# A change to a kernel

A Trainium2 kernel in Tile for eight cores. Each change is traced through the code before it is run; then its result is given, and at the end why.

## The reference

~~~python
import numpy as np
import jax
import jax.numpy as jnp
def _softmax(x, axis=-1):
    return jax.nn.softmax(x, axis=axis)
def _gelu(x):
    return jax.nn.gelu(x, approximate=True)
def _silu(x):
    return jax.nn.silu(x)
def _sigmoid(x):
    return jax.nn.sigmoid(x)
def _layernorm(x, axis=-1, eps=1e-05):
    m = jnp.mean(x, axis=axis, keepdims=True)
    v = jnp.var(x, axis=axis, keepdims=True)
    return (x - m) / jnp.sqrt(v + eps)
def _scatter_add(tgt, idx, src, axis=0):
    return tgt.at[idx].add(src)
def _segment_sum(src, seg, n):
    return jax.ops.segment_sum(src, seg, n)
kernel_name = 'mk_conv_seq_d1_conv_nchw256_r2_31b3e3'
def setup_float32(seed: int=0):
    np.random.seed(seed)
    _w = jnp.asarray
    def _rec_inputs():
        import jax
        import jax.numpy as jnp
        _gk = jax.random.key(0)
        x = 7.22e-05 + 1 * jax.random.normal(jax.random.fold_in(_gk, 1), (8, 128, 32, 32), jnp.float32)
        return x
    x = _rec_inputs()
    def _L0_conv_setup():
        import jax, jax.numpy as jnp
        import numpy as np
        BN_EPS = 1e-05
        key = jax.random.key(0)
        ks = jax.random.split(key, 8)
        B, C, H, W = (8, 128, 32, 32)
        Ci = 64
        s_in = 1.0 / np.sqrt(C)
        s_int = 1.0 / np.sqrt(Ci)
        return {'x': jax.random.normal(ks[0], (B, C, H, W), jnp.float32), 'w_g': jax.random.normal(ks[1], (Ci, C), jnp.float32) * s_in, 'b_g': jnp.zeros((Ci,), jnp.float32), 'w_theta': jax.random.normal(ks[2], (Ci, C), jnp.float32) * s_in, 'b_theta': jnp.zeros((Ci,), jnp.float32), 'w_phi': jax.random.normal(ks[3], (Ci, C), jnp.float32) * s_in, 'b_phi': jnp.zeros((Ci,), jnp.float32), 'w_out': jax.random.normal(ks[4], (C, Ci), jnp.float32) * s_int, 'b_out': jnp.zeros((C,), jnp.float32), 'bn_gamma': jnp.ones((C,), jnp.float32), 'bn_beta': jnp.zeros((C,), jnp.float32), 'bn_mean': jnp.zeros((C,), jnp.float32), 'bn_var': jnp.ones((C,), jnp.float32)}
    _L0_conv_all = _L0_conv_setup()
    _L0_conv_in = {k: v for k, v in _L0_conv_all.items() if k in ('w_g', 'b_g', 'w_theta', 'b_theta', 'w_phi', 'b_phi', 'w_out', 'b_out', 'bn_gamma', 'bn_beta', 'bn_mean', 'bn_var')}
    del _L0_conv_all
    return {'x': x, 'L0_conv_w_g': _L0_conv_in['w_g'], 'L0_conv_b_g': _L0_conv_in['b_g'], 'L0_conv_w_theta': _L0_conv_in['w_theta'], 'L0_conv_b_theta': _L0_conv_in['b_theta'], 'L0_conv_w_phi': _L0_conv_in['w_phi'], 'L0_conv_b_phi': _L0_conv_in['b_phi'], 'L0_conv_w_out': _L0_conv_in['w_out'], 'L0_conv_b_out': _L0_conv_in['b_out'], 'L0_conv_bn_gamma': _L0_conv_in['bn_gamma'], 'L0_conv_bn_beta': _L0_conv_in['bn_beta'], 'L0_conv_bn_mean': _L0_conv_in['bn_mean'], 'L0_conv_bn_var': _L0_conv_in['bn_var']}
def reference_float32(x, L0_conv_w_g, L0_conv_b_g, L0_conv_w_theta, L0_conv_b_theta, L0_conv_w_phi, L0_conv_b_phi, L0_conv_w_out, L0_conv_b_out, L0_conv_bn_gamma, L0_conv_bn_beta, L0_conv_bn_mean, L0_conv_bn_var):
    import jax
    import jax.numpy as jnp
    def _L0_conv_ref(x, w_g, b_g, w_theta, b_theta, w_phi, b_phi, w_out, b_out, bn_gamma, bn_beta, bn_mean, bn_var):
        import jax, jax.numpy as jnp
        import numpy as np
        BN_EPS = 1e-05
        B, C, H, W = x.shape
        Ci = w_g.shape[0]
        N = H * W
        g = (jnp.einsum('bchw,oc->bhwo', x, w_g) + b_g).reshape(B, N, Ci)
        theta = (jnp.einsum('bchw,oc->bhwo', x, w_theta) + b_theta).reshape(B, N, Ci)
        phi = (jnp.einsum('bchw,oc->bohw', x, w_phi) + b_phi[:, None, None]).reshape(B, Ci, N)
        att = jax.nn.softmax(jnp.einsum('bnc,bcm->bnm', theta, phi), axis=-1)
        y = jnp.einsum('bnm,bmc->bnc', att, g).reshape(B, H, W, Ci)
        out = jnp.einsum('bhwc,oc->bohw', y, w_out) + b_out[:, None, None]
        inv = bn_gamma / jnp.sqrt(bn_var + BN_EPS)
        out = out * inv[:, None, None] + (bn_beta - bn_mean * inv)[:, None, None]
        return x + out
    def _gn(v, G=32, eps=1e-05):
        B_, C_, H_, W_ = v.shape
        g = v.reshape(B_, G, C_ // G, H_, W_)
        m = jnp.mean(g, axis=(2, 3, 4), keepdims=True)
        s = jnp.var(g, axis=(2, 3, 4), keepdims=True)
        return ((g - m) / jnp.sqrt(s + eps)).reshape(v.shape)
    def _ln_c(v, eps=1e-06):
        m = jnp.mean(v, axis=1, keepdims=True)
        s = jnp.var(v, axis=1, keepdims=True)
        return (v - m) / jnp.sqrt(s + eps)
    def _ln_t(v, eps=1e-05):
        m = jnp.mean(v, axis=-1, keepdims=True)
        s = jnp.var(v, axis=-1, keepdims=True)
        return (v - m) / jnp.sqrt(s + eps)
    def _to_tokens(v):
        B_, C_, H_, W_ = v.shape
        return v.reshape(B_, C_, H_ * W_).transpose(0, 2, 1)
    def _from_tokens(t, like):
        B_, C_, H_, W_ = like.shape
        return t.transpose(0, 2, 1).reshape(B_, C_, H_, W_)
    x = _L0_conv_ref(x, L0_conv_w_g, L0_conv_b_g, L0_conv_w_theta, L0_conv_b_theta, L0_conv_w_phi, L0_conv_b_phi, L0_conv_w_out, L0_conv_b_out, L0_conv_bn_gamma, L0_conv_bn_beta, L0_conv_bn_mean, L0_conv_bn_var)
    return x
_drawn_inputs = setup_float32
def setup_float32(seed=0):
    import zlib
    import numpy as np
    out = dict(_drawn_inputs(seed))
    spreads = {'L0_conv_b_g': (0.0, 0.1),
     'L0_conv_b_theta': (0.0, 0.1),
     'L0_conv_b_phi': (0.0, 0.1),
     'L0_conv_b_out': (0.0, 0.1),
     'L0_conv_bn_gamma': (1.0, 0.2),
     'L0_conv_bn_beta': (0.0, 0.1),
     'L0_conv_bn_mean': (0.0, 0.1),
     'L0_conv_bn_var': (1.0, 0.2)}
    factors = {}
    for name, (base, spread) in spreads.items():
        noise = np.random.default_rng([zlib.crc32(name.encode()), seed]).standard_normal(out[name].shape)
        drawn = base * np.exp(spread * noise) if base else spread * noise
        out[name] = jnp.asarray(drawn.astype(out[name].dtype))
    for name, factor in factors.items():
        out[name] = (out[name] * factor).astype(out[name].dtype)
    return out
def setup_inputs():
    return {k: jnp.asarray(v).astype(jnp.bfloat16) for k, v in setup_float32(0).items()}
def reference(**inputs):
    out = reference_float32(**{k: v.astype(jnp.float32) for k, v in inputs.items()})
    return jax.tree.map(lambda v: v.astype(jnp.bfloat16), out)
~~~

## The kernel

This version passes the check below.

~~~python
import concourse.bass as bass
import concourse.tile as tile
from concourse import masks, mybir
from concourse.libnrt import get_dma_mask_from_physical, logical_to_physical_core_id
from concourse.libnrt import CoreAddress
F32 = mybir.dt.float32
BF16 = mybir.dt.bfloat16
ACT = mybir.ActivationFunctionType
ALU = mybir.AluOpType
ET = mybir.EngineType
N = 1024
NB = 8
PIECES = [(0, 256), (256, 256), (512, 256), (768, 256)]
SHIFT = 44.0
R_LO, R_HI = 2.0 ** -60, 2.0 ** 90
def input_shard_spec():
    return {"x": (("core_a", "core_b", "hbm"), None, None, None)}
def _rank0_route(arm):
    base = arm.logical - arm.logical % 8
    me = arm.pa.phys
    phys = logical_to_physical_core_id(base % 128, arm.node_id_4)
    dst = CoreAddress.from_physical(phys)
    return dict(pid=dst.pnc, routing_id=dst.rid, dma_engine_mask=get_dma_mask_from_physical(me, phys))
def kernel(tc, ins, outs):
    nc = tc.nc
    out = outs[0]
    p = "L0_conv_"
    col = lambda name: ins[p + name][:].rearrange("(p o) -> p o", o=1)
    with (
        tc.sbuf_pool(name="const", bufs=1) as cp,
        tc.sbuf_pool(name="work", bufs=2) as wp,
        tc.psum_pool(name="ps", bufs=2) as pp,
    ):
        wth = cp.tile([64, 128], BF16, name="wth")
        wph = cp.tile([64, 128], BF16, name="wph")
        wg = cp.tile([64, 128], BF16, name="wg")
        wout = cp.tile([128, 64], BF16, name="wout")
        x = cp.tile([128, N], BF16, name="x")
        bth = cp.tile([64, 1], BF16, name="bth")
        bg = cp.tile([64, 1], BF16, name="bg")
        vecs = {k: cp.tile([128, 1], BF16, name="v_" + k) for k in ("b_out", "bn_gamma", "bn_beta", "bn_mean", "bn_var")}
        xin = ins["x"][0].rearrange("c h w -> c (h w)")
        nc.sync.dma_start(out=wth[:], in_=ins[p + "w_theta"][:, :])
        nc.sync.dma_start(out=wph[:], in_=ins[p + "w_phi"][:, :])
        for lo, hi in ((0, 128), (128, 512), (512, N)):
            nc.sync.dma_start(out=x[:, lo:hi], in_=xin[:, lo:hi])
        nc.sync.dma_start(out=wout[:], in_=ins[p + "w_out"][:, :])
        nc.gpsimd.dma_start(out=bth[:], in_=col("b_theta"))
        nc.gpsimd.dma_start(out=wg[:], in_=ins[p + "w_g"][:, :])
        for k in ("bn_var", "bn_gamma", "bn_mean", "b_out", "bn_beta"):
            nc.sync.dma_start(out=vecs[k][:], in_=col(k))
        nc.sync.dma_start(out=bg[:], in_=col("b_g"))
        warm = cp.tile([128, 512], BF16, name="warm")
        nc.vector.memset(warm[:], 0.0)
        ident = cp.tile([128, 128], BF16, name="ident")
        masks.make_identity(nc, ident[:])
        half = cp.tile([128, 1], F32, name="half")
        nc.gpsimd.memset(half[:], -0.5)
        gp = cp.tile([128, NB, 129], BF16, name="gp")
        nc.gpsimd.memset(gp[:, :, 128:129], 1.0)
        every = [cp.tile([128, NB, w], BF16, name=f"every{i}") for i, (lo, w) in enumerate(PIECES)]
        mine = [cp.tile([128, w], BF16, name=f"mine{i}") for i, (lo, w) in enumerate(PIECES)]
        inv = cp.tile([128, 1], F32, name="inv")
        e0 = cp.tile([128, 1], F32, name="e0")
        e = cp.tile([128, 1], F32, name="e")
        xe = cp.tile([128, N], F32, name="xe")
        a = cp.tile([128, 128], BF16, name="a")
        u = cp.tile([128, 1], F32, name="u")
        t = cp.tile([128, N], BF16, name="t")
        wosT = cp.tile([64, 128], BF16, name="wosT")
        g2 = cp.tile([128, 128], BF16, name="g2")
        rall = cp.tile([128, NB], F32, name="rall")
        okw = cp.tile([128, NB], F32, name="okw")
        okp = cp.tile([128, 1], BF16, name="okp")
        cnt = cp.tile([1, 1], F32, name="cnt")
        cnts = cp.tile([1, NB, 1], F32, name="cnts")
        total = cp.tile([1, 1], mybir.dt.int32, name="total")
        prs = {}
        zs = {}
        zns = {}
        def heat(name, *widths):
            d = pp.tile([128, max(widths)], F32, name=f"heat_{name}", tag="st")
            for w in widths:
                nc.tensor.matmul(d[:, 0:w], warm[:, 0:128], warm[:, 0:w], start=True, stop=True)
        def t_mm(lo, hi, tag):
            t_ps = pp.tile([128, hi - lo], F32, name=f"t_ps{lo}", tag=tag)
            nc.tensor.matmul(t_ps[:], a[:], x[:, lo:hi], start=True, stop=True)
            return t_ps
        def t_add(t_ps, lo, hi):
            nc.vector.tensor_scalar(t[:, lo:hi], t_ps[:], u[:], None, ALU.add)
        def score_mm(i, s, lo, hi, base=0):
            for m in range(lo, hi):
                nc.tensor.matmul(s[:, m - base, :], x[:, m * 128:(m + 1) * 128], t[:, i * 128:(i + 1) * 128], start=True, stop=True)
        def new_scores(i):
            prs[i] = wp.tile([128, NB, 128], BF16, name=f"p{i}", tag="p", bufs=3)
            return pp.tile([128, NB, 128], F32, name=f"s{i}", tag="st")
        def expo(i, s):
            nc.scalar.activation(prs[i][:], s[:], ACT.Exp, bias=-SHIFT)
        def scores(i):
            s = new_scores(i)
            score_mm(i, s, 0, NB)
            expo(i, s)
        def value_mm(i, lo, hi):
            if lo == 0:
                zs[i] = pp.tile([128, 129], F32, name=f"z{i}", tag="z")
            for m in range(lo, hi):
                nc.tensor.matmul(zs[i][:], prs[i][:, m, :], gp[:, m, :], start=(m == 0), stop=(m == NB - 1))
        def normalise(i):
            r = rall[:, i:i + 1]
            nc.vector.reciprocal(r, zs[i][:, 128:129])
            zns[i] = wp.tile([128, 128], BF16, name=f"zn{i}", tag="zn")
            nc.vector.tensor_scalar(zns[i][:], zs[i][:, 0:128], r, None, ALU.mult)
        def finish(i):
            o = pp.tile([128, 128], F32, name=f"o{i}", tag="ot")
            nc.tensor.matmul(o[:], zns[i][:], ident[:], start=True, stop=True)
            lo = i * 128
            k = max(j for j, (l, w) in enumerate(PIECES) if l <= lo)
            off = lo - PIECES[k][0]
            nc.vector.scalar_tensor_tensor(mine[k][:, off:off + 128], o[:], inv[:], xe[:, lo:lo + 128], ALU.mult, ALU.add)
        with tc.manual_schedule(engines={ET.PE, ET.Activation, ET.DVE}):
            heat("load", *([512] * 5))
            a_ps = pp.tile([128, 128], F32, name="a_ps", tag="ot")
            nc.tensor.matmul(a_ps[:], wth[:], wph[:], start=True, stop=True)
            nc.vector.tensor_copy(a[:], a_ps[:])
            heat("fold", 512)
            t0 = pp.tile([128, 128], F32, name="t0", tag="ot")
            nc.tensor.matmul(t0[:], a[:], x[:, 0:128], start=True, stop=False)
            heat("bias", 128)
            nc.tensor.matmul(t0[:], wph[:], bth[:].to_broadcast([64, 128]), start=False, stop=True)
            nc.vector.tensor_copy(t[:, 0:128], t0[:])
            u_ps = pp.tile([128, 1], F32, name="u_ps", tag="ot")
            nc.tensor.matmul(u_ps[:], wph[:], bth[:], start=True, stop=True)
            nc.vector.tensor_copy(u[:], u_ps[:])
            t1 = t_mm(128, 256, "st")
            t_add(t1, 128, 256)
            t2 = t_mm(256, 512, "st")
            prs[0] = wp.tile([128, NB, 128], BF16, name="p0", tag="p", bufs=3)
            s0 = [pp.tile([128, 4, 128], F32, name=f"s0_{h}", tag="z") for h in range(2)]
            score_mm(0, s0[0], 0, 4)
            nc.scalar.activation(prs[0][:, 0:4, :], s0[0][:], ACT.Exp, bias=-SHIFT)
            wosT_ps = pp.tile([64, 128], BF16, name="wosT_ps", tag="ot")
            nc.tensor.transpose(wosT_ps[:], wout[:], ident[:])
            nc.vector.tensor_copy(wosT[:], wosT_ps[:])
            score_mm(0, s0[1], 4, NB, 4)
            nc.scalar.activation(prs[0][:, 4:NB, :], s0[1][:], ACT.Exp, bias=-SHIFT)
            s1 = new_scores(1)
            score_mm(1, s1, 0, 4)
            g2_ps = pp.tile([128, 128], F32, name="g2_ps", tag="ot")
            nc.tensor.matmul(g2_ps[:], wg[:], wosT[:], start=True, stop=True)
            nc.vector.tensor_copy(g2[:], g2_ps[:])
            t_add(t2, 256, 512)
            score_mm(1, s1, 4, NB)
            expo(1, s1)
            for h in range(2):
                g_ps = pp.tile([128, 4, 128], F32, name=f"g_ps{h}", tag="z")
                for k in range(4):
                    m = 4 * h + k
                    nc.tensor.matmul(g_ps[:, k, :], x[:, m * 128:(m + 1) * 128], g2[:], start=True, stop=True)
                nc.vector.tensor_copy(gp[:, 4 * h:4 * h + 4, 0:128], g_ps[:])
            scores(2)
            t3 = t_mm(512, 1024, "ot")
            t_add(t3, 512, 1024)
            e_ps = pp.tile([128, 1], F32, name="e_ps", tag="ot")
            nc.tensor.matmul(e_ps[:], wosT[:], bg[:], start=True, stop=True)
            nc.vector.tensor_copy(e0[:], e_ps[:])
            nc.gpsimd.tensor_scalar(inv[:], vecs["bn_var"][:], 1e-5, None, ALU.add)
            nc.gpsimd.tensor_tensor(inv[:], inv[:], half[:], ALU.pow)
            nc.gpsimd.tensor_tensor(inv[:], inv[:], vecs["bn_gamma"][:], ALU.mult)
            nc.gpsimd.tensor_tensor(e[:], vecs["b_out"][:], vecs["bn_mean"][:], ALU.subtract)
            nc.gpsimd.tensor_tensor(e[:], e[:], e0[:], ALU.add)
            nc.gpsimd.tensor_tensor(e[:], e[:], inv[:], ALU.mult)
            nc.gpsimd.tensor_tensor(e[:], e[:], vecs["bn_beta"][:], ALU.add)
            value_mm(0, 0, 4)
            scores(3)
            value_mm(0, 4, NB)
            for i in range(NB):
                if i > 0:
                    if 1 < i < NB - 2:
                        scores(i + 2)
                    value_mm(i, 0, NB)
                if i < NB - 1:
                    normalise(i)
                if i < 4:
                    lo = i * 256
                    nc.vector.tensor_scalar(xe[:, lo:lo + 256], x[:, lo:lo + 256], e[:], None, ALU.add)
                if 0 < i < NB - 2:
                    finish(i - 1)
            finish(NB - 3)
            normalise(NB - 1)
            finish(NB - 2)
            finish(NB - 1)
            nc.vector.tensor_scalar(okw[:], rall[:], R_LO, None, ALU.is_ge)
            nc.vector.scalar_tensor_tensor(okw[:], rall[:], R_HI, okw[:], ALU.is_le, ALU.mult)
            with nc.allow_low_precision(reason="holds only 0 and 1"):
                nc.vector.tensor_reduce(okp[:], okw[:], mybir.AxisListType.X, ALU.min)
            cnt_ps = pp.tile([1, 1], F32, name="cnt_ps", tag="z")
            nc.tensor.matmul(cnt_ps[:], okp[:], gp[:, 0, 128:129], start=True, stop=True)
            nc.vector.tensor_copy(cnt[:], cnt_ps[:])
        groups = [list(range(8))]
        flat = out.rearrange("b c h w -> c b (h w)")
        with tc.collective(replica_groups=groups, shared_outs=[ev[:] for ev in every] + [cnts[:]], sems=len(PIECES) + 1) as cc:
            for arm in tc.SwitchCoreId([ET.Pool, ET.SP], n=128):
                rank = arm.logical % 8
                route = _rank0_route(arm)
                for k, (lo, w) in enumerate(PIECES):
                    for h in range(0, w if rank else 0, 128):
                        cc.remote_dma(every[k][:, rank, h:h + 128], mine[k][:, h:h + 128], remote_sem=cc.sems[k], **route)
                if rank == 0:
                    cc.wait_entry_barrier(synchronizes=[])
                    inc = 0
                    for r in range(1, 8):
                        src = logical_to_physical_core_id((arm.logical - rank + r) % 128, arm.node_id_4)
                        inc += get_dma_mask_from_physical(src, arm.pa.phys).bit_count()
                    for k, (lo, w) in enumerate(PIECES):
                        cc.wait_inc(cc.sems[k], inc * (w // 128), acquire=[every[k][:]])
                        nc.sync.dma_start(out=flat[:, 0, lo:lo + w], in_=mine[k][:])
                        nc.sync.dma_start(out=flat[:, 1:NB, lo:lo + w], in_=every[k][:, 1:NB, :])
            got = cc.remote_dma_broadcast_einops(cnts[:], cnt[:], remote_sem=cc.sems[-1], repeat="R p f -> S p R f")
            cc.wait_inc(cc.sems[-1], got, acquire=[cnts[:]])
        with nc.allow_low_precision(reason="holds only whole numbers up to 1024"):
            nc.vector.tensor_reduce(total[:], cnts[:].rearrange("p r f -> p (r f)"), mybir.AxisListType.X, ALU.add)
        good = nc.values_load(total[:], skip_runtime_bounds_check_because="only compared with a constant")
        with tc.If(good < 128 * NB, preferred_fallthrough_block=False):
            mx = cp.tile([128, NB], F32, name="mx")
            minef = cp.tile([128, N], BF16, name="minef")
            everyf = cp.tile([128, NB, N], BF16, name="everyf")
            for i in range(NB):
                lo = i * 128
                s = pp.tile([128, N], F32, name=f"fs{i}", tag="st")
                for h in range(0, N, 512):
                    nc.tensor.matmul(s[:, h:h + 512], t[:, lo:lo + 128], x[:, h:h + 512], start=True, stop=True)
                nc.vector.tensor_reduce(mx[:, i:i + 1], s[:], mybir.AxisListType.X, ALU.max, negate=True)
                pf = wp.tile([128, N], BF16, name=f"fp{i}", tag="p", bufs=3)
                nc.scalar.activation(pf[:], s[:], ACT.Exp, bias=mx[:, i:i + 1])
                pt_ps = pp.tile([128, NB, 128], BF16, name=f"fpt_ps{i}", tag="ot")
                for m in range(NB):
                    nc.tensor.transpose(pt_ps[:, m, :], pf[:, m * 128:(m + 1) * 128], ident[:])
                pt = wp.tile([128, NB, 128], BF16, name=f"fpt{i}", tag="fpt")
                nc.vector.tensor_copy(pt[:], pt_ps[:])
                z = pp.tile([128, 129], F32, name=f"fz{i}", tag="z")
                for m in range(NB):
                    nc.tensor.matmul(z[:], pt[:, m, :], gp[:, m, :], start=(m == 0), stop=(m == NB - 1))
                nc.vector.reciprocal(rall[:, i:i + 1], z[:, 128:129])
                zn = wp.tile([128, 128], BF16, name=f"fzn{i}", tag="zn")
                nc.vector.tensor_scalar(zn[:], z[:, 0:128], rall[:, i:i + 1], None, ALU.mult)
                o = pp.tile([128, 128], F32, name=f"fo{i}", tag="z")
                nc.tensor.matmul(o[:], zn[:], ident[:], start=True, stop=True)
                nc.vector.scalar_tensor_tensor(minef[:, lo:lo + 128], o[:], inv[:], xe[:, lo:lo + 128], ALU.mult, ALU.add)
            with tc.collective(replica_groups=groups, shared_outs=[everyf[:]], sems=1) as cf:
                inc = cf.remote_dma_broadcast_einops(everyf[:], minef[:], remote_sem=cf.sems[0], repeat="R p f -> S p R f")
                cf.wait_inc(cf.sems[0], inc, acquire=[everyf[:]])
            nc.sync.dma_start(out=flat[:, :, :], in_=everyf[:])
~~~

## The check

Each version is built for the chip and then run in the instruction-level simulator with its race detector on. The run must end, and the outputs must be finite and agree with the reference within bounds. A version can fail by a data race, a semaphore race, a deadlock, NaN or inf, wrong values, a read of memory that it has not written, or a refusal by the build. The simulator fills memory that was never written with NaN and refuses most reads of bytes that still belong to an earlier tile. Tile gives a tile its slot at its first write; tiles of one tag take their slots in the order in which the code first writes them, while other ready work may be reordered; a deadlock over slots is found when the kernel is built.

## Change 1, to the kernel above

~~~diff
--- before.py
+++ after.py
@@ -11,7 +11,7 @@
 N = 1024
 NB = 8
 PIECES = [(0, 256), (256, 256), (512, 256), (768, 256)]
-SHIFT = 44.0
+SHIFT = 60.0
 R_LO, R_HI = 2.0 ** -60, 2.0 ** 90
 def input_shard_spec():
     return {"x": (("core_a", "core_b", "hbm"), None, None, None)}
~~~

### Trace

1. The diff has one hunk. `SHIFT = 44.0` becomes `SHIFT = 60.0`. The constant is read only as `bias=-SHIFT` in `expo(i, s)` and in the two half-block activations of block 0. It reaches `prs[i]` (tag "p"), then `zs[i]` in PSUM, `rall`, the test against `R_LO, R_HI`, and `cnt`. No shape, slot, bank, semaphore or index changes.

2. Is the operand legal? Each of these three activations is an `nc.scalar.activation` with `ACT.Exp, bias=-SHIFT`, in `expo(i, s)` for instance `nc.scalar.activation(prs[i][:], s[:], ACT.Exp, bias=-SHIFT)`. A float -60.0 stands where -44.0 stood, and the Trainium skill's ScalarE page says that scale and bias may be immediates or per-partition pointers, applied in one fp32 multiply-add. -60 is exact in fp32, so the operand keeps its form.

3. How large are the scores? Channels of `x` are unit normal and the weights carry 1/sqrt(128), so each of the 64 components of theta and phi has variance near 1. A score is a sum of 64 products, with standard deviation about 8 overall. By row the deviation runs roughly from 5 to 12. Over 1024 columns a row maximum is therefore about 15 for the quietest rows and 40 to 50 for the loudest. The bias of spread 0.1 moves this little. The phi bias is left out, which adds only a per-row constant that softmax removes.

4. Can exp overflow or become inf? The largest argument is about 50 - 60 = -10, against about 6 at the old shift. Overflow moves further away.

5. Can the terms that matter underflow? bf16 has fp32's exponent range, with smallest normal 2^-126, about e^-87.3. A term survives as a normal when s is at least -27.3. In a quiet row with maximum 15, a term at s = -27 weighs e^-42 of the leading one, so losing it changes nothing at bf16 precision. Its leading term is e^-45, about 2^-65. That closes for quiet rows; loud rows sit higher.

6. Can the denominator become 0, making `nc.vector.reciprocal(r, zs[i][:, 128:129])` inf? Column 128 of `gp` is 1.0 from `nc.gpsimd.memset(gp[:, :, 128:129], 1.0)`, so z's last column is the sum of exponentials. The log-sum-exp of 1024 scores centred near 0 is at least about ln 1024 = 6.9. Thus the sum is at least e^-53.1, about 2^-77, and a realistic quiet row gives e^-42. The reciprocal is at most 2^77, finite in fp32. Numerators of a few times e^-42 in fp32 PSUM are also normal, and `zs[i][:, 0:128]` times `r` returns to order 1 before the bf16 write to `zns[i]`.

7. Does the range test now fail and send the run into the fallback? `okw` needs `rall` between 2^-60 and 2^90. The upper limit means a sum of at least 2^-90 = e^-62.4, hence log-sum-exp of at least -2.4 at shift 60. Even the floor of 6.9 clears it by 9. The lower limit means log-sum-exp up to 60 + 41.6 = 101.6; loud rows reach about 50. So all eight columns of `rall` give 1 on every partition.

8. The count by hand: for i = 0, a middle i = 4 and i = 7, `okw[:, i]` is 1, so the min is 1 in `okp` and the matmul with the ones column gives `cnt` = 128. Eight cores give `total` = 1024, and `good < 128 * NB` is 1024 < 1024, false. The block under `tc.If` stays untaken, as long as the other seven batches have the same distribution, which the drawing gives.

9. Does precision change? The sum s - 60 is rounded in fp32 near magnitude 20 to 50, an error near 2^-19 absolute; the exponential's relative error is far below the bf16 rounding of `prs`. The same common factor e^-16 enters numerator and denominator and cancels, since both come from the same bf16 `prs` tile. The Exp table's fit error of some hundred ULP is likewise far below bf16.

10. Ordering: instructions, tags "p", "st", "z" and "ot", and the semaphore counts in `cc.wait_inc` do not involve SHIFT. The one data-dependent branch was settled in step 8.

11. Forecast: the riskiest access is the reciprocal of a smaller sum, closed by the floor of about 2^-77 against fp32 normals and the `R_HI` limit 2^90. The normalised result should match the reference, so a pass is expected; the remaining doubt is an unusually quiet row, with ample margin.

Verdict before the run: it passes the check (chance of passing: 96 in 100).

### Result

The version passed the check.

## Why change 1 passed

A near version produced NaN or inf:

~~~text
concourse.bass_interp.WorkerFailure: Worker process crashed during simulation: 1 (exit code 1), 2 (exit code 1), 3 (exit code 1), 4 (exit code 1), 5 (exit code 1), 6 (exit code 1), 7 (exit code 1), 8 (exit code 1)
Worker 1 raised bass_rust.NonfiniteError: rall_157 has 128 nonfinite elements, 100%
(The other workers' errors are in this exception's `raised`, and on stderr.)
~~~

From that version to this one:

~~~diff
--- before.py
+++ after.py
@@ -12,5 +12,5 @@
 NB = 8
 PIECES = [(0, 256), (256, 256), (512, 256), (768, 256)]
-SHIFT = 200.0
+SHIFT = 60.0
 R_LO, R_HI = 2.0 ** -60, 2.0 ** 90
 def input_shard_spec():
~~~

The softmax cancels any constant shift, because one `prs` tile feeds both the numerators and the ones column of `gp`. The risk is therefore range only. The weakest place is `nc.vector.reciprocal(r, zs[i][:, 128:129])`: if every exponential of a row underflows, the sum is 0 and `rall` becomes inf.

`SHIFT = 60.0` keeps the sum away from that. Scores have a deviation near 8 and centre near 0, so a row's log-sum-exp is at least about 6.9. The sum is then at least about 2^-77 and its reciprocal at most about 2^77. This also lies under `R_HI`, 2^90, and log-sum-exps near 50 in the loudest rows stay well below the 101.6 that `R_LO` allows, so `okw` should hold 1 throughout, `total` should reach 1024 and the `tc.If` block should stay untaken.

The near version shows the other side. With `SHIFT = 200.0`, even a score of 50 gives e^-150, below the smallest fp32 subnormal, 2^-149 or about e^-103. Every entry of a row becomes 0. The message, "rall_157 has 128 nonfinite elements, 100%", fits one whole column of reciprocals of 0. That it is inf rather than NaN is likely; the message does not say.

The deciding rule is arithmetic on the code's constants, confirmed by the message. In that version `R_HI` would likely have rejected inf and sent the run to the max-subtracting block, but the simulator stopped first (not run).

On a chip. No chip run of this version is shown, and a pass in the simulator leaves that open.

The trace in hindsight. The forecast was right, and by the real cause. Step 6 decided it, with step 7 for the guard. Recounted: 6.9 - 60 = -53.1, about 2^-77; 2^90 is e^62.4, so the lower limit on log-sum-exp is -2.4; 2^60 is e^41.6, so the upper limit is 101.6; -87.3 + 60 = -27.3.



Steps 3 and 8 rested on estimates of the score spread and on the other batches being alike. The result settles that no row produced a nonfinite reciprocal and that the output is right. It does not show which side of `tc.If` ran.

To carry over. When a fixed softmax shift changes, compare the smallest row's log-sum-exp minus the shift with fp32's underflow limit and with any range guard on the reciprocal, and the largest score minus the shift with overflow.
